# A change to a kernel

A Trainium2 kernel in raw Bass. Each change is traced through the code before it is run; then its result is given, and at the end why.

## The kernel

This version passes the check below.

~~~python
import concourse.bass as bass
from concourse import mybir
from contextlib import ExitStack
BATCH, FEATURES, D = 2048, 27, 128
SMALL_VOCAB = 1000
ONEHOT_TABLES = 11
HALF, TILE = 256, 128
HALVES = BATCH // HALF
FIRST, LAST = 0, HALVES - 1
PAD = 32
GROUP = 4
J = HALF // GROUP
PG = FEATURES - 1
PAIRS = FEATURES * PG // 2
CHUNK_AT = (0, 120, 231, 351)
CHUNKS = tuple(b - a for a, b in zip(CHUNK_AT, CHUNK_AT[1:]))
CHUNK = max(CHUNKS)
H1, H2 = 512, 256
HIGH, LOW = 0, 1
def is_half(i, h):
    return isinstance(i, int) and i == h
def slots(vocabs):
    onehot = [f for f in range(FEATURES) if vocabs[f] == SMALL_VOCAB][:ONEHOT_TABLES]
    gathered = [f for f in range(FEATURES) if f not in onehot]
    return gathered, onehot
def pair_rows(order):
    rows = []
    for f in range(1, FEATURES):
        for g in range(f):
            a, b = max(order[f], order[g]), min(order[f], order[g])
            rows.append(D + a * (a - 1) // 2 + b)
    return rows
def pair_reads():
    reads = []
    for n in range(PG):
        at = n * (n + 1) // 2
        c = [at < edge for edge in CHUNK_AT[1:]].index(True)
        cuts = (0, 16, n + 1) if n + 1 in (17, 19, 23) else (0, n + 1)
        for a, b in zip(cuts, cuts[1:]):
            reads.append((n, c, at - CHUNK_AT[c] + a, a, b))
    return reads
def dlrm_tower(nc, bottom, ids, ids_onehot, tables, w_bottom_a, w_pairs, w_bottom_b, b1, w2, b2, w3, scratch, out):
    fp32, fp32r, i32 = mybir.dt.float32, mybir.dt.float32r, mybir.dt.int32
    ALU = mybir.AluOpType
    ACT = mybir.ActivationFunctionType
    gathered, onehot = slots([t.shape[0] for t in tables])
    NG, NO = len(gathered), len(onehot)
    VB = 8
    VP = SMALL_VOCAB // VB
    VP_A = VP // 16 * 16
    FQ = 4
    TQ = (NG + FQ - 1) // FQ
    RAWS = 5
    units = [tuple(range(q, min(q + 2, NO))) for q in range(0, NO, 2)]
    VS = 2
    parts = [(n, v0) for n in range(len(units)) for v0 in range(0, VB, VS)]
    ID_SLOTS = 3
    HOT_SLOTS = 4
    assert len(units) == 6 and len(parts) % HOT_SLOTS == 0 and TQ == 4 and VP <= 128
    plan = ([("hot", 0), ("hot", 1), ("tile", 0, 0), ("hot", 2), ("tile", 0, 1), ("hot", 3), ("tile", 0, 2), ("hot", 4),
             ("tile", 0, 3), ("hot", 5)] + [("tile", 1, u) for u in range(TQ)])
    BUILDS = len(plan)
    BUILD_BANKS, GRAM_BANKS = 2, 4
    banks = [use[1] % BUILD_BANKS if use[0] == "hot" else
             BUILD_BANKS + use[2] % GRAM_BANKS if use[1] == 0 else (use[2] + len(units)) % BUILD_BANKS for use in plan]
    def bank_slots(u):
        return range(u * FQ, min((u + 1) * FQ, NG))
    def nth(*use):
        return plan.index(use)
    HOTS = len(parts)
    HOTS_INSIDE = HOTS - len(units)
    def parts_of(n):
        return [a for a in range(HOTS) if parts[a][0] == n]
    def ends_unit(a):
        return a == parts_of(parts[a][0])[-1]
    def inside_before(a):
        return len([b for b in range(a) if not ends_unit(b)])
    EARLY = 2
    JT = TILE // GROUP
    DUO = GROUP // 2
    STRIP = DUO * PAD
    GB = JT // 4
    GRAMS = 4
    GM = STRIP + DUO * FEATURES - 1
    EB = JT // 2
    GR = (GROUP - 1) * PAD + PG
    RB = 4
    RG = (PG + RB - 1) // RB
    M1, M2 = H1 // 128, H2 // 128
    reads = pair_reads()
    SOME_READS = 8
    CHUNK_READS = [len([r for r in reads if r[1] == c]) for c in range(3)]
    DENSE = M1 + M2 + 1
    TAIL = RG + 3
    def use_1(i, m):
        return (TAIL if is_half(i, LAST) else 0) + m
    def use_2(i, m):
        return use_1(i, M1 + m)
    def use_y(i):
        return use_1(i, M1 + M2)
    ctx = ExitStack()
    with ctx:
        def sb(name, shape, dt):
            return ctx.enter_context(nc.sbuf_tensor(name, shape, dt))
        def sem(name):
            return ctx.enter_context(nc.semaphore(name))
        KIB = 1024
        arena_at = (nc.sbuf_base + 31) // 32 * 32
        arena = sb("arena", [128, 20 * KIB // 4], fp32)
        weight_arena_at = (nc.sbuf_base + 31) // 32 * 32
        weight_arena = sb("weight_arena", [128, 14 * KIB // 4], fp32)
        def in_arena(name, shape, dt, at):
            return nc.alloc_sbuf_tensor_at(name, shape, dt, offset=arena_at + at)
        def in_weight_arena(name, shape, dt, at):
            return nc.alloc_sbuf_tensor_at(name, shape, dt, offset=weight_arena_at + at)
        raw = in_arena("raw", [128, RAWS, VB * D], fp32, 0)
        gram = in_arena("gram", [GM, 2, DUO, PG, JT], fp32, 0)
        gram_end = in_arena("gram_end", [GR, PG, J], fp32, 0)
        packed = in_arena("packed", [J, GROUP, PAIRS], fp32, 13 * KIB // 2)
        pairX = in_arena("pairX", [CHUNK, 3, HALF], fp32, 13 * KIB)
        h2 = in_arena("h2", [128, M2, HALF], fp32, 16 * KIB)
        y = in_arena("y", [1, HALF], fp32, 18 * KIB)
        w1p_raw = in_weight_arena("w1p_raw", [CHUNK, 3, H1], fp32, 0)
        w1b_raw = in_weight_arena("w1b_raw", [128, H1], fp32, 6 * KIB)
        w1b_more = in_weight_arena("w1b_more", [128, H1], fp32, 12 * KIB)
        pairT = in_weight_arena("pairT", [CHUNK, 2, 3, HALF], fp32r, 0)
        h1 = in_weight_arena("h1", [128, M1, HALF], fp32, 6 * KIB)
        embT = sb("embT", [128, HALF, FEATURES], fp32)
        rows = sb("rows", [128, 2, NG * D], fp32)
        idx = sb("idx", [128, BATCH // TILE, FEATURES], i32)
        table = sb("table", [128, NO, 2, VB * D], fp32r)
        id_raw = sb("id_raw", [128, ID_SLOTS, 2, HALF], i32)
        hot = sb("hot", [128, HOT_SLOTS, VS, 2, HALF], fp32r)
        vocab_i = sb("vocab_i", [128, VB], i32)
        vocab = sb("vocab", [128, VB], fp32)
        ident = sb("ident", [128, 128], fp32)
        bot = sb("bot", [128, HALF], fp32)
        botT = sb("botT", [128, 2, HALF], fp32r)
        w1p = sb("w1p", [CHUNK, 2, 3, H1], fp32r)
        w1b = sb("w1b", [128, 2, H1], fp32r)
        w2s = sb("w2s", [128, M1, H2], fp32)
        w3s = sb("w3s", [128, M2], fp32)
        b1s = sb("b1s", [128, M1], fp32)
        b2s = sb("b2s", [128, M2], fp32)
        ps_build = [ctx.enter_context(nc.psum_tensor(f"ps_build{i}", [128, 512], fp32)) for i in range(BUILD_BANKS)]
        ps_gram = [ctx.enter_context(nc.psum_tensor(f"ps_gram{i}", [128, 1024], fp32)) for i in range(2)]
        ps_dense = [ctx.enter_context(nc.psum_tensor(f"ps_dense{i}", [128, 512], fp32)) for i in range(2)]
        consts_made = sem("consts_made")
        weights_in = sem("weights_in")
        idx_in = [sem(f"idx_in{s}") for s in range(2)]
        rows_in = [[sem(f"rows_in{t}_{u}") for u in range(TQ)] for t in range(2)]
        raw_in = [sem(f"raw_in{s}") for s in range(RAWS)]
        id_in = [sem(f"id_in{s}") for s in range(ID_SLOTS)]
        bot_in = sem("bot_in")
        gram_out = sem("gram_out")
        pairs_in = [sem(f"pairs_in{c}") for c in range(3)]
        table_high = sem("table_high")
        table_low = sem("table_low")
        w1b_added = sem("w1b_added")
        weights_high = sem("weights_high")
        weights_low = sem("weights_low")
        loads_begun = sem("loads_begun")
        gathers_begun = sem("gathers_begun")
        hot_made = sem("hot_made")
        hot_used = sem("hot_used")
        built = sem("built")
        emb_done = sem("emb_done")
        grammed = [sem(f"grammed{b}") for b in range(2)]
        gram_dve = sem("gram_dve")
        gram_act = sem("gram_act")
        densed = sem("densed")
        bot_high = sem("bot_high")
        bot_low = sem("bot_low")
        pair_high = sem("pair_high")
        pair_low = sem("pair_low")
        h1_made = sem("h1_made")
        dense_act = sem("dense_act")
        pack_dve = sem("pack_dve")
        pack_act = sem("pack_act")
        dve_step = sem("dve_step")
        id_shifted = sem("id_shifted")
        out_done = sem("out_done")
        WEIGHT_LOADS = 7
        TILE_OUT = 16 * GROUP
        def gram_piece(t, b):
            src = gram_banks[b][0:GM, 0:GB * DUO * PG].rearrange("p (g c) -> p c g", g=GB)
            return gram[:, t].rearrange("p k n j -> p (k n) j")[:, :, b * GB:(b + 1) * GB], src
        def end_piece(t, b):
            src = gram_banks[2 * t + b][0:GR, 0:EB * PG].rearrange("p (g n) -> p n g", n=PG)
            return gram_end[:, :, t * JT + b * EB:t * JT + (b + 1) * EB], src
        gram_banks = [b[:, h * 512:(h + 1) * 512] for b in ps_gram for h in (0, 1)]
        all_banks = ps_dense + gram_banks + ps_build
        def build_at(s):
            return (ps_build + gram_banks)[banks[s]]
        def dense_at(i, w):
            ring = all_banks if is_half(i, LAST) else ps_dense
            return ring[w % len(ring)]
        def pack_pieces(u):
            for n in range(u * RB, min((u + 1) * RB, PG)):
                f = n + 1
                at = f * (f - 1) // 2
                src = dense_at(LAST, u)[0:J, (n % RB) * 128:(n % RB + 1) * 128]
                yield packed[0:J, :, at:at + f], src.rearrange("p (k g) -> p k g", k=GROUP)[:, :, 0:f]
        block = ctx.enter_context(nc.Block())
        @block.sync
        def _(sp):
            def load_idx(s, t0, t1):
                src = ids.rearrange("(t p) f -> p t f", p=TILE)
                sp.dma_start(idx[:, t0:t1, :], src[:, t0:t1, :]).then_inc(idx_in[s], 16)
            def load_ids(at, n):
                unit = units[n]
                src = ids_onehot[unit[0]:unit[-1] + 1, bass.ds(at, HALF)]
                s = n % ID_SLOTS
                sp.dma_start(id_raw[:, s, 0:len(unit), :],
                             src.unsqueeze(0).broadcast_to([128, len(unit), HALF])).then_inc(id_in[s], 16)
            def load_bottom(at):
                sp.dma_start(bot[:, :], bottom[:, bass.ds(at, HALF)]).then_inc(bot_in, 16)
            def load_table(q):
                src = tables[onehot[q]].rearrange("(p v) d -> p (v d)", v=VB)
                sp.dma_start(raw[0:VP_A, q % RAWS, :], src[0:VP_A, :]).then_inc(raw_in[q % RAWS], 16)
                sp.dma_start(raw[VP_A:VP, q % RAWS, :], src[VP_A:VP, :]).then_inc(raw_in[q % RAWS], 16)
            def store(i, at):
                sp.wait_ge(dense_act, (M2 + 1) * (i + 1))
                sp.sem_inc(loads_begun, 1)
                sp.dma_start(out[bass.ds(at, HALF), :].rearrange("b o -> o b"), y[:, :]).then_inc(out_done, 16)
            def next_ids(i, m, at, n):
                sp.wait_ge(hot_made, HOTS * i + parts_of(m)[-1] + 1)
                sp.sem_inc(loads_begun, 1)
                load_ids(at, n)
            def next_bottom(i, at):
                sp.wait_ge(bot_low, i)
                sp.sem_inc(loads_begun, 1)
                load_bottom(at)
            def write_gram(i, t):
                sp.wait_ge(gram_dve, GRAMS * i + 2 * (t + 1))
                sp.wait_ge(gram_act, GRAMS * i + 2 * (t + 1))
                sp.sem_inc(loads_begun, 1)
                for k in range(GROUP):
                    row = k // DUO * STRIP + k % DUO * FEATURES
                    src = gram[row:row + PG, t, k % DUO, :, :].rearrange("p n j -> p (n j)")
                    sp.dma_start(scratch[t * GROUP + k, :, :, :].rearrange("r n j -> r (n j)"), src).then_inc(gram_out, 16)
            def read_pairs(i, some):
                if 0 in some:
                    sp.wait_ge(gram_out, TILE_OUT * 2 * (i + 1))
                    sp.sem_inc(loads_begun, 1)
                src = scratch.rearrange("g r n j -> r g n j")
                for s in some:
                    n, c, p, a, b = reads[s]
                    sp.dma_start(pairX[p:p + b - a, c, :].rearrange("p (g j) -> p g j", j=JT),
                                 src[a:b, :, n, :]).then_inc(pairs_in[c], 16)
            def half(i, at, more=True):
                next_ids(i, 0, at, 3)
                write_gram(i - 1, 1)
                next_ids(i, 1, at, 4)
                read_pairs(i - 1, range(SOME_READS))
                next_ids(i, 2, at, 5)
                read_pairs(i - 1, range(SOME_READS, len(reads)))
                if more:
                    next_ids(i, 3, at + HALF, 0)
                next_bottom(i, at)
                if more:
                    next_ids(i, 4, at + HALF, 1)
                    next_ids(i, 5, at + HALF, 2)
                    write_gram(i, 0)
                store(i - 1, at - HALF)
            load_idx(0, 0, 1)
            load_ids(0, 0)
            load_table(0)
            load_ids(0, 1)
            load_table(1)
            load_table(2)
            load_ids(0, 2)
            load_table(3)
            load_idx(1, 1, BATCH // TILE)
            load_table(4)
            for q in range(RAWS, NO):
                sp.wait_ge(table_low, q - RAWS + 1)
                sp.sem_inc(loads_begun, 1)
                load_table(q)
                if q == 6:
                    next_ids(0, 0, 0, 3)
                if q == 8:
                    next_ids(0, 1, 0, 4)
                if q == 9:
                    next_ids(0, 2, 0, 5)
            load_bottom(0)
            next_ids(0, 3, HALF, 0)
            next_ids(0, 4, HALF, 1)
            next_ids(0, 5, HALF, 2)
            write_gram(0, 0)
            half(1, HALF)
            with sp.Fori(2, LAST) as i:
                half(i, sp.snap(i * HALF))
            half(LAST, LAST * HALF, False)
            store(LAST, LAST * HALF)
            sp.wait_ge(out_done, 16 * HALVES)
        @block.gpsimd
        def _(pool):
            nc.gpsimd.iota(vocab_i[:, :], pattern=[[1, VB]], base=0, channel_multiplier=VB).then_inc(consts_made, 1)
            nc.gpsimd.memset(ident[:, :], 0.0).then_inc(consts_made, 1)
            pool.wait_ge(consts_made, 2)
            nc.gpsimd.affine_select(out=ident[:, :], in_=ident[:, :], compare_op=ALU.not_equal, fill=1.0, base=0,
                                    pattern=[[-1, 128]], channel_multiplier=1).then_inc(consts_made, 1)
            def gather(i, t):
                for u in range(TQ):
                    if i > 0:
                        pool.wait_ge(built, BUILDS * (i - 1) + nth("tile", t, u) + 1)
                    pool.sem_inc(gathers_begun, 1)
                    for s in bank_slots(u):
                        f = gathered[s]
                        nc.gpsimd.indirect_dma_start(
                            rows[:, t, s * D:(s + 1) * D], None, tables[f],
                            bass.IndirectOffsetOnAxis(idx[:, 2 * i + t, f:f + 1], 0)).then_inc(rows_in[t][u], 16)
            pool.wait_ge(idx_in[0], 16)
            gather(0, 0)
            pool.wait_ge(idx_in[1], 16)
            gather(0, 1)
            for i in range(1, HALVES):
                for t in range(2):
                    gather(i, t)
        @block.vector
        def _(dve):
            def low_part(dst, whole, high):
                return nc.vector.tensor_tensor(dst, whole, high.bitcast(fp32), ALU.subtract)
            def split_table(q):
                dve.wait_ge(table_high, q + 1)
                low_part(table[0:VP, q, LOW, :], raw[0:VP, q % RAWS, :], table[0:VP, q, HIGH, :]).then_inc(table_low, 1)
            def make_hot(i, a):
                n, v0 = parts[a]
                w = len(units[n])
                shifted = id_raw[0:VP, n % ID_SLOTS, 0:w, :].bitcast(fp32)
                if v0 == 0:
                    s = n % ID_SLOTS
                    per_half = len(range(s, len(units), ID_SLOTS))
                    dve.wait_ge(id_in[s], 16 * (per_half * i + n // ID_SLOTS + 1))
                    nc.vector.tensor_scalar(shifted, id_raw[0:VP, n % ID_SLOTS, 0:w, :], vocab[0:VP, 0:1], None,
                                            ALU.subtract).then_inc(id_shifted, 1)
                    dve.wait_ge(id_shifted, len(units) * i + n + 1)
                if a >= HOT_SLOTS or not is_half(i, FIRST):
                    h, used = (i, a - HOT_SLOTS) if a >= HOT_SLOTS else (i - 1, a - HOT_SLOTS + HOTS)
                    if ends_unit(used):
                        dve.wait_ge(built, BUILDS * h + nth("hot", parts[used][0]) + 1)
                    else:
                        dve.wait_ge(hot_used, HOTS_INSIDE * h + inside_before(used) + 1)
                for v in range(VS):
                    last = nc.vector.tensor_scalar(hot[0:VP, a % HOT_SLOTS, v, 0:w, :], shifted, float(v0 + v), None,
                                                   ALU.is_equal)
                last.then_inc(hot_made, 1)
            def empty_gram(i, t):
                if t == 0 and not is_half(i, FIRST):
                    dve.wait_ge(gram_out, TILE_OUT * 2 * i)
                if is_half(i, LAST):
                    dve.wait_ge(grammed[0], GRAMS * LAST + t + 1)
                    nc.vector.tensor_copy(*end_piece(t, 0)).then_inc(gram_dve, 1)
                else:
                    for n in range(2):
                        dve.wait_ge(grammed[0], GRAMS * i + 2 * t + n + 1)
                        nc.vector.tensor_copy(*gram_piece(t, 2 * n + 0)).then_inc(gram_dve, 1)
            def bottom_low(i):
                dve.wait_ge(bot_high, i + 1)
                low_part(botT[:, LOW, :], bot[:, :], botT[:, HIGH, :]).then_inc(bot_low, 1)
            def pairs_low(i, c):
                n = CHUNKS[c]
                dve.wait_ge(pair_high, 3 * i + c + 1)
                whole = dense_at(i, RG + c)[0:n, 0:HALF] if is_half(i, LAST) else pairX[0:n, c, :]
                low_part(pairT[0:n, LOW, c, :], whole, pairT[0:n, HIGH, c, :]).then_inc(pair_low, 1)
            def add_w1b():
                dve.wait_ge(weights_in, 16 * WEIGHT_LOADS)
                nc.vector.tensor_tensor(w1b_raw[:, :], w1b_raw[:, :], w1b_more[:, :], ALU.add).then_inc(w1b_added, 1)
            def split_weights():
                dve.wait_ge(weights_high, 1)
                low_part(w1p[:, LOW, :, :], w1p_raw[:, :, :], w1p[:, HIGH, :, :]).then_inc(weights_low, 1)
                dve.wait_ge(weights_high, 2)
                low_part(w1b[:, LOW, :], w1b_raw[:, :], w1b[:, HIGH, :]).then_inc(weights_low, 1)
            def half(i, more=True):
                for a in range(HOT_SLOTS, HOTS):
                    make_hot(i, a)
                    if a == HOT_SLOTS + 1:
                        bottom_low(i - 1)
                    if is_half(i, FIRST + 1) and a == HOTS - 4:
                        add_w1b()
                if is_half(i, FIRST + 1):
                    split_weights()
                for c in range(3):
                    pairs_low(i - 1, c)
                grams(i, more)
            def grams(i, more=True):
                for t in range(2):
                    empty_gram(i, t)
                    for a in ((0, 1), (2, 3))[t] if more else ():
                        make_hot(i + 1, a)
            dve.wait_ge(consts_made, 1)
            nc.vector.tensor_copy(vocab[:, :], vocab_i[:, :]).then_inc(dve_step, 1)
            dve.wait_ge(dve_step, 1)
            for n, unit in enumerate(units):
                for a in parts_of(n):
                    make_hot(FIRST, a)
                for q in unit:
                    split_table(q)
            grams(FIRST)
            half(1)
            with dve.Fori(2, LAST) as i:
                half(i)
            half(LAST, False)
            bottom_low(LAST)
            for u in range(0, RG, 2):
                dve.wait_ge(densed, DENSE * LAST + u + 1)
                for dst, src in pack_pieces(u):
                    last = nc.vector.tensor_copy(dst, src)
                last.then_inc(pack_dve, 1)
            for c in range(3):
                pairs_low(LAST, c)
        @block.scalar
        def _(act):
            def load_weights():
                for dst, src in ((w1b_raw[:, :], w_bottom_a), (w1b_more[:, :], w_bottom_b),
                                 (w1p_raw[:, :, :], w_pairs.rearrange("(c p) h -> p c h", c=3)),
                                 (w2s[:, :, :], w2.rearrange("(c p) h -> p c h", p=128)),
                                 (w3s[:, :], w3), (b1s[:, :], b1), (b2s[:, :], b2)):
                    act.dma_start(dst, src).then_inc(weights_in, 16)
            def split_table(q):
                act.wait_ge(raw_in[q % RAWS], 32 * (q // RAWS + 1))
                nc.scalar.copy(table[0:VP, q, HIGH, :], raw[0:VP, q % RAWS, :]).then_inc(table_high, 1)
            def split_weights(n):
                if n == 1:
                    act.wait_ge(weights_in, 16 * WEIGHT_LOADS)
                    nc.scalar.copy(w1p[:, HIGH, :, :], w1p_raw[:, :, :]).then_inc(weights_high, 1)
                if n == 3:
                    act.wait_ge(w1b_added, 1)
                    nc.scalar.copy(w1b[:, HIGH, :], w1b_raw[:, :]).then_inc(weights_high, 1)
                if n == 4:
                    act.wait_ge(weights_low, 2)
            def emb_hot(i, p):
                s = nth("hot", p)
                act.wait_ge(built, BUILDS * i + s + 1)
                n = len(units[p])
                src = build_at(s)[:, 0:n * HALF].rearrange("p (q b) -> p b q", q=n)
                f = NG + units[p][0]
                nc.scalar.copy(embT[:, :, f:f + n], src).then_inc(emb_done, 1)
            def emb_tile(i, t, u):
                s = nth("tile", t, u)
                n = len(bank_slots(u))
                act.wait_ge(built, BUILDS * i + s + 1)
                src = build_at(s)[:, 0:n * 128].rearrange("p (f b) -> p b f", f=n)
                nc.scalar.copy(embT[:, t * TILE:(t + 1) * TILE, u * FQ:u * FQ + n], src).then_inc(emb_done, 1)
            def empty_gram(i, t):
                if t == 0 and not is_half(i, FIRST):
                    act.wait_ge(gram_out, TILE_OUT * 2 * i)
                if is_half(i, LAST):
                    act.wait_ge(grammed[1], GRAMS * LAST + t + 1)
                    nc.scalar.copy(*end_piece(t, 1)).then_inc(gram_act, 1)
                else:
                    for n in range(2):
                        act.wait_ge(grammed[1], GRAMS * i + 2 * t + n + 1)
                        nc.scalar.copy(*gram_piece(t, 2 * n + 1)).then_inc(gram_act, 1)
            def bottom_high(i):
                act.wait_ge(bot_in, 16 * (i + 1))
                nc.scalar.copy(botT[:, HIGH, :], bot[:, :]).then_inc(bot_high, 1)
            def pairs_high(i, c):
                n = CHUNKS[c]
                if is_half(i, LAST):
                    act.wait_ge(densed, DENSE * i + RG + c + 1)
                    whole = dense_at(i, RG + c)[0:n, 0:HALF]
                else:
                    act.wait_ge(pairs_in[c], 16 * CHUNK_READS[c] * (i + 1))
                    whole = pairX[0:n, c, :]
                nc.scalar.copy(pairT[0:n, HIGH, c, :], whole).then_inc(pair_high, 1)
            def layer1(i, m):
                w = use_1(i, m)
                act.wait_ge(densed, DENSE * i + w + 1)
                bank = dense_at(i, w)[:, 0:HALF]
                nc.scalar.activation(h1[:, m, :], bank, ACT.Relu, bias=b1s[:, m:m + 1]).then_inc(h1_made, 1)
            def layer2(i, m):
                w = use_2(i, m)
                act.wait_ge(densed, DENSE * i + w + 1)
                nc.scalar.activation(h2[:, m, :], dense_at(i, w)[:, 0:HALF], ACT.Relu,
                                     bias=b2s[:, m:m + 1]).then_inc(dense_act, 1)
            def layer3(i):
                w = use_y(i)
                act.wait_ge(densed, DENSE * i + w + 1)
                if not is_half(i, FIRST):
                    act.wait_ge(out_done, 16 * i)
                bank = dense_at(i, w)[0:1, 0:HALF]
                if is_half(i, LAST):
                    nc.scalar.copy(y[:, :].rearrange("p (j k) -> p k j", k=GROUP),
                                   bank.rearrange("p (k j) -> p k j", k=GROUP)).then_inc(dense_act, 1)
                else:
                    nc.scalar.copy(y[:, :].rearrange("p (t j k) -> p t k j", t=2, k=GROUP),
                                   bank.rearrange("p (t k j) -> p t k j", t=2, k=GROUP)).then_inc(dense_act, 1)
            def features(i, dense=None):
                for use in plan[0:BUILDS - TQ + EARLY]:
                    if use[0] == "hot":
                        emb_hot(i, use[1])
                        if is_half(i, FIRST + 1):
                            split_weights(use[1])
                    else:
                        emb_tile(i, use[1], use[2])
                    if use == ("hot", 0) and dense is not None:
                        bottom_high(dense)
            def first_tile(i, dense=None):
                if dense is not None:
                    for c in range(3):
                        pairs_high(dense, c)
                empty_gram(i, 0)
            def second_rows(i, dense=None):
                if dense is not None:
                    layer1(dense, 0)
                    layer1(dense, 1)
                emb_tile(i, 1, 2)
                if dense is not None:
                    layer1(dense, 2)
                    layer1(dense, 3)
                    layer2(dense, 0)
                    layer2(dense, 1)
                emb_tile(i, 1, 3)
                if dense is not None:
                    layer3(dense)
            def half(i, dense):
                features(i, dense)
                first_tile(i, dense)
                second_rows(i, dense)
                empty_gram(i, 1)
            for q in range(4):
                split_table(q)
            emb_hot(FIRST, 0)
            split_table(4)
            split_table(5)
            emb_hot(FIRST, 1)
            emb_tile(FIRST, 0, 0)
            split_table(6)
            split_table(7)
            emb_hot(FIRST, 2)
            emb_tile(FIRST, 0, 1)
            split_table(8)
            split_table(9)
            load_weights()
            emb_hot(FIRST, 3)
            emb_tile(FIRST, 0, 2)
            split_table(10)
            emb_hot(FIRST, 4)
            emb_tile(FIRST, 0, 3)
            emb_hot(FIRST, 5)
            for u in range(EARLY):
                emb_tile(FIRST, 1, u)
            first_tile(FIRST)
            second_rows(FIRST)
            empty_gram(FIRST, 1)
            half(1, 0)
            with act.Fori(2, LAST) as i:
                half(i, i - 1)
            half(LAST, LAST - 1)
            bottom_high(LAST)
            for u in range(1, RG, 2):
                act.wait_ge(densed, DENSE * LAST + u + 1)
                for dst, src in pack_pieces(u):
                    last = nc.scalar.copy(dst, src)
                last.then_inc(pack_act, 1)
            for c in range(3):
                pairs_high(LAST, c)
            for m in range(M1):
                layer1(LAST, m)
            for m in range(M2):
                layer2(LAST, m)
            layer3(LAST)
        @block.tensor
        def _(pe):
            def build_bank(i, s):
                same = [n for n in range(BUILDS) if banks[n] == banks[s]]
                if s > same[0]:
                    pe.wait_ge(emb_done, BUILDS * i + same[same.index(s) - 1] + 1)
                elif not is_half(i, FIRST):
                    pe.wait_ge(emb_done, BUILDS * (i - 1) + same[-1] + 1)
                    if banks[s] >= BUILD_BANKS:
                        pe.wait_ge(gram_dve, GRAMS * i)
                        pe.wait_ge(gram_act, GRAMS * i)
                return build_at(s)
            def dense_bank(i, w):
                if is_half(i, LAST):
                    freed = w - len(all_banks)
                    if w == 0:
                        pe.wait_ge(dense_act, (M2 + 1) * i)
                    if 0 <= freed < RG:
                        pe.wait_ge(pack_act if freed % 2 else pack_dve, freed // 2 + 1)
                    elif RG <= freed < TAIL:
                        pe.wait_ge(pair_low, 3 * i + freed - RG + 1)
                elif w < 2:
                    if not is_half(i, FIRST):
                        pe.wait_ge(dense_act, (M2 + 1) * i - w)
                elif w < 2 + M1:
                    pe.wait_ge(h1_made, M1 * i + w - 1)
                else:
                    pe.wait_ge(dense_act, (M2 + 1) * i + 1)
                return dense_at(i, w)
            def onehot_unit(i, n):
                s = nth("hot", n)
                bank = build_bank(i, s)
                for a in parts_of(n):
                    v0 = parts[a][1]
                    if is_half(i, FIRST) and v0 == 0:
                        pe.wait_ge(table_low, units[n][-1] + 1)
                    pe.wait_ge(hot_made, HOTS * i + a + 1)
                    for q in range(len(units[n])):
                        for v in range(VS):
                            row = (v0 + v) * D
                            for bits in (HIGH, LOW):
                                last = nc.tensor.matmul(bank[:, q * HALF:(q + 1) * HALF],
                                                        table[0:VP, units[n][q], bits, row:row + D],
                                                        hot[0:VP, a % HOT_SLOTS, v, q, :],
                                                        start=(v0 == v == q == bits == 0),
                                                        stop=(v0 == VB - VS and v == VS - 1 and bits == LOW),
                                                        skip_group_check=True)
                    last.then_inc(built if ends_unit(a) else hot_used, 1)
            def transpose_tile(i, t, u):
                pe.wait_ge(rows_in[t][u], 16 * len(bank_slots(u)) * (i + 1))
                bank = build_bank(i, nth("tile", t, u))
                for f, s in enumerate(bank_slots(u)):
                    last = nc.tensor.transpose(bank[:, f * 128:(f + 1) * 128], rows[:, t, s * D:(s + 1) * D], ident[:, :])
                last.then_inc(built, 1)
            def pair_products(i, t):
                pe.wait_ge(emb_done, BUILDS * i + (BUILDS if t else BUILDS - TQ))
                for b in range(4):
                    if t == 1 and b % 2 == 0:
                        pe.wait_ge(gram_dve, GRAMS * i + b // 2 + 1)
                    if t == 1 and b % 2 == 1:
                        pe.wait_ge(gram_act, GRAMS * i + b // 2 + 1)
                    for g in range(GB):
                        for q in range(2):
                            at = t * TILE + (b * GB + g) * GROUP + q * DUO
                            x = embT[:, at:at + DUO, :]
                            last = nc.tensor.matmul(
                                gram_banks[b][STRIP * q:STRIP * q + GM - STRIP, g * DUO * PG:(g + 1) * DUO * PG],
                                x.rearrange("p k g -> p (k g)")[:, 0:GM - STRIP], x[:, :, 1:FEATURES],
                                start=True, stop=True, tile_position=(0, STRIP * q))
                    last.then_inc(grammed[b % 2], 1)
            def end_products(t):
                pe.wait_ge(emb_done, BUILDS * LAST + (BUILDS if t else BUILDS - TQ))
                for b in range(2):
                    for g in range(EB):
                        for k in range(GROUP):
                            x = embT[:, t * TILE + (b * EB + g) * GROUP + k, :]
                            last = nc.tensor.matmul(gram_banks[2 * t + b][PAD * k:PAD * k + PG, g * PG:(g + 1) * PG],
                                                    x[:, 0:PG], x[:, 1:FEATURES], start=True, stop=True,
                                                    tile_position=(0, PAD * k))
                    last.then_inc(grammed[b], 1)
            def split_product(bank, w, x, first=False, end=False):
                for m, (a, b) in enumerate(((HIGH, HIGH), (HIGH, LOW), (LOW, HIGH))):
                    last = nc.tensor.matmul(bank, w(a), x(b), start=(first and m == 0), stop=(end and m == 2))
                return last
            def layer1_bottom(i, m):
                if m == 0:
                    pe.wait_ge(bot_low, i + 1)
                if m == 0 and is_half(i, FIRST):
                    pe.wait_ge(weights_low, 2)
                split_product(dense_bank(i, use_1(i, m))[:, 0:HALF], lambda a: w1b[:, a, m * 128:(m + 1) * 128],
                              lambda b: botT[:, b, :], first=True)
            def layer1_pairs(i, m):
                for c in range(3):
                    n = CHUNKS[c]
                    if m == 0:
                        pe.wait_ge(pair_low, 3 * i + c + 1)
                    last = split_product(dense_at(i, use_1(i, m))[:, 0:HALF],
                                         lambda a: w1p[0:n, a, c, m * 128:(m + 1) * 128],
                                         lambda b: pairT[0:n, b, c, :], end=(c == 2))
                last.then_inc(densed, 1)
            def layer2(i, m, chunks=range(M1)):
                w = use_2(i, m)
                bank = dense_bank(i, w) if 0 in chunks else dense_at(i, w)
                cols = slice(m * 128, (m + 1) * 128)
                for c in chunks:
                    if m == 0:
                        pe.wait_ge(h1_made, M1 * i + c + 1)
                    last = nc.tensor.matmul(bank[:, 0:HALF], w2s[:, c, cols], h1[:, c, :], start=(c == 0), stop=(c == M1 - 1))
                if M1 - 1 in chunks:
                    last.then_inc(densed, 1)
            def layer3(i):
                bank = dense_bank(i, use_y(i))
                for c in range(M2):
                    pe.wait_ge(dense_act, (M2 + 1) * i + c + 1)
                    last = nc.tensor.matmul(bank[0:1, 0:HALF], w3s[:, c:c + 1], h2[:, c, :],
                                            start=(c == 0), stop=(c == M2 - 1))
                last.then_inc(densed, 1)
            def relayout():
                pe.wait_ge(gram_dve, GRAMS * LAST + 2)
                pe.wait_ge(gram_act, GRAMS * LAST + 2)
                for u in range(RG):
                    bank = dense_bank(LAST, u)
                    for n in range(u * RB, min((u + 1) * RB, PG)):
                        last = nc.tensor.transpose(bank[0:J, (n % RB) * 128:(n % RB) * 128 + GR], gram_end[0:GR, n, :],
                                                   ident[0:GR, 0:GR])
                    last.then_inc(densed, 1)
            def pairs_back():
                pe.wait_ge(pack_dve, (RG + 1) // 2)
                pe.wait_ge(pack_act, RG // 2)
                for c in range(3):
                    bank = dense_bank(LAST, RG + c)
                    for k in range(GROUP):
                        last = nc.tensor.transpose(bank[0:CHUNKS[c], k * J:(k + 1) * J],
                                                   packed[0:J, k, CHUNK_AT[c]:CHUNK_AT[c + 1]], ident[0:J, 0:J])
                    last.then_inc(densed, 1)
            def features(i):
                for use in plan[0:BUILDS - TQ + EARLY]:
                    if use[0] == "hot":
                        onehot_unit(i, use[1])
                    else:
                        transpose_tile(i, use[1], use[2])
            def first_tile(i):
                if is_half(i, LAST):
                    end_products(0)
                else:
                    pair_products(i, 0)
            def second_rows(i, dense=None):
                if dense is not None:
                    for m in (0, 1):
                        layer1_bottom(dense, m)
                        layer1_pairs(dense, m)
                transpose_tile(i, 1, 2)
                if dense is not None:
                    for m in (2, 3):
                        layer1_bottom(dense, m)
                        layer1_pairs(dense, m)
                    for m in range(M2):
                        layer2(dense, m)
                transpose_tile(i, 1, 3)
                if dense is not None:
                    layer3(dense)
            def second_tile(i):
                if is_half(i, LAST):
                    end_products(1)
                else:
                    pair_products(i, 1)
            def half(i, dense):
                features(i)
                first_tile(i)
                second_rows(i, dense)
                second_tile(i)
            pe.wait_ge(consts_made, 3)
            features(FIRST)
            first_tile(FIRST)
            second_rows(FIRST)
            second_tile(FIRST)
            half(1, 0)
            with pe.Fori(2, LAST) as i:
                half(i, i - 1)
            half(LAST, LAST - 1)
            relayout()
            pairs_back()
            for m in range(M1):
                layer1_bottom(LAST, m)
            for m in range(M1):
                layer1_pairs(LAST, m)
            for chunks in (range(M1 - 1), [M1 - 1]):
                for m in range(M2):
                    layer2(LAST, m, chunks)
            layer3(LAST)
def kernel(**inputs):
    import numpy as _np
    import concourse.bacc as _bacc
    from concourse import mybir as _mybir
    from concourse.bass_utils import run_bass_kernel_spmd as _run
    nc = _bacc.Bacc("TRN2", target_bir_lowering=False, num_devices=1, dynamic_dma_scratch_size=4096)
    tables = [_np.asarray(inputs[f"tbl_{f}"]) for f in range(FEATURES)]
    ids = _np.asarray(inputs["ids"])
    w1 = _np.asarray(inputs["W_top1"])
    gathered, onehot = slots([t.shape[0] for t in tables])
    bottom = _np.asarray(inputs["r_bottom_mlp_out"])
    by_tile = bottom.reshape(2 * HALVES, TILE // GROUP, GROUP, D).transpose(3, 0, 2, 1).reshape(D, BATCH)
    by_half = bottom.reshape(HALVES, J, GROUP, D).transpose(3, 0, 2, 1).reshape(D, BATCH)
    w_pairs = _np.zeros((3, CHUNK, H1), w1.dtype)
    for c in range(3):
        w_pairs[c, 0:CHUNKS[c]] = w1[pair_rows(gathered + onehot)[CHUNK_AT[c]:CHUNK_AT[c + 1]]]
    layouts = {
        "bottom": _np.concatenate([by_tile[:, 0:LAST * HALF], by_half[:, LAST * HALF:]], axis=1),
        "ids": ids,
        "ids_onehot": ids[:, onehot].T,
        "w_bottom_a": w1[0:D],
        "w_pairs": w_pairs.reshape(3 * CHUNK, H1),
        "w_bottom_b": w1[D + PAIRS:],
        "b1": _np.asarray(inputs["b_top1"]).reshape(H1 // 128, 128).T,
        "w2": _np.asarray(inputs["W_top2"]),
        "b2": _np.asarray(inputs["b_top2"]).reshape(H2 // 128, 128).T,
        "w3": _np.asarray(inputs["W_top3"]).reshape(H2 // 128, 128).T,
    }
    arrays, args = {}, {}
    def operand(name, a):
        a = _np.ascontiguousarray(a)
        arrays[name + "_dram"] = a
        return nc.dram_tensor(name + "_dram", a.shape, _mybir.dt.from_np(a.dtype), kind="ExternalInput").ap()
    for name, a in layouts.items():
        args[name] = operand(name, a)
    args["tables"] = [operand(f"tbl_{f}", t) for f, t in enumerate(tables)]
    args["scratch"] = nc.dram_tensor("gram_dram", (2 * GROUP, PG, PG, TILE // GROUP), _mybir.dt.float32, kind="Internal").ap()
    args["out"] = nc.dram_tensor("y_dram", (BATCH, 1), _mybir.dt.float32, kind="ExternalOutput").ap()
    dlrm_tower(nc, **args)
    r = _run(nc, [arrays], core_ids=[0])
    return r.results[0]["y_dram"]
~~~

## The check

Each version is built for the chip and then run in the instruction-level simulator with its race detector on. The run must end, and the outputs must be finite and agree with the reference within bounds. A version can fail by a data race, a semaphore race, a deadlock, NaN or inf, wrong values, a read of memory that it has not written, or a refusal by the build. The simulator fills memory that was never written with NaN and refuses most reads of bytes that still belong to an earlier tile.

## Change 1, to the kernel above

~~~diff
--- before.py
+++ after.py
@@ -3,7 +3,7 @@
 from contextlib import ExitStack
 BATCH, FEATURES, D = 2048, 27, 128
 SMALL_VOCAB = 1000
-ONEHOT_TABLES = 11
+ONEHOT_TABLES = 12
 HALF, TILE = 256, 128
 HALVES = BATCH // HALF
 FIRST, LAST = 0, HALVES - 1
@@ -537,6 +537,7 @@
             emb_hot(FIRST, 3)
             emb_tile(FIRST, 0, 2)
             split_table(10)
+            split_table(11)
             emb_hot(FIRST, 4)
             emb_tile(FIRST, 0, 3)
             emb_hot(FIRST, 5)
~~~

### Trace

1. Hunk 1: `ONEHOT_TABLES` 11 to 12. It touches `NO`, `NG`, the last unit, `table`, `rows`, `raw` reuse, `raw_in[1]`, the `table_high`/`table_low` counts, `embT` columns, `ids_onehot` and the weight row order. Hunk 2: ACT gains `split_table(11)` before `emb_hot(FIRST, 4)`, touching `raw` slot 1 and `table[.., 11, HIGH]`.

2. Shapes. Given at least twelve 1000-row tables, NO = 12 and NG = 15. Units are (0,1)..(10,11), so six; parts = 24, and 24 % 4 = 0; TQ = (15+3)//4 = 4. The assert holds. The input tables are not printed; the slice `[:ONEHOT_TABLES]` acts as a cap, which suggests more exist but does not prove it. With only 11, index 11 would exceed `table`.

3. Does SBUF still fit? `table` grows by 8192 B and `rows` shrinks by 1024 B. Bytes: arena 20480, weight_arena 14336 (34816), embT 27648 (62464), rows 15360 (77824), idx 1728 (79552), table 98304 (177856), id_raw 6144 (184000), hot 16384 (200384), vocab pair 64 (200448), ident 512 (200960), bot 1024 (201984), botT 2048 (204032), w1p 12288 (216320), w1b 4096 (220416), w2s 4096 (224512), three small ones padded to 32 (224608). The Trainium skill's SBUF page gives 224 KiB active less the descriptor scratch. Here `dynamic_dma_scratch_size=4096`, leaving 225280. Headroom is 672 B, out of which any small builder constants must come. The old total, 217440, already exceeded 208 KiB, so the smaller scratch does count. It fits, narrowly.

4. Raw slot for table 11: 11 % 5 = 1, shared with 1 and 6. SP runs `for q in range(RAWS, NO)` to q = 11 and waits `table_low` >= 7, which is table 6's low split. That split waited `table_high` >= 7, so both readers of slot 1 are done. `raw_in[1]` was waited to 64 by then; the new load brings 96, and ACT waits 32*(2+1) = 96. Each wait demands all increments issued so far, so no partial count can meet it.

5. Can ACT's early wait for table 11 close a cycle? It needs SP to reach q = 11. Before that SP needs hot_made 4, 8 and 12 at q = 6, 8, 9, then table_low 6 and 7. Low 7 follows unit 3's hots on DVE. Their slots are released by unit 2 on PE, whose bank was drained by `emb_hot(FIRST, 0)`. Ids for unit 3 are loaded at q = 6. ACT has already made high 7 and passed `emb_hot(FIRST, 3)`, so nothing depends on its later copies. DVE's unit 5 then splits 10 and 11; PE waits `units[5][-1] + 1` = 12, and DVE reaches exactly 12. No cycle.

6. Arena overlay: `gram` is 2*2*26*32*4 = 13312 B at 0, over slot 1 (4 to 8 KiB). Could ACT write gram while DVE reads raw table 11? ACT waits `grammed[1]`; the PE products follow unit 5's wait for table_low 12. DVE's gram write follows ACT's high split through table_high and grammed. Closed. None of the weight loads goes to this arena.

7. Unit 5 in PSUM: columns 0:512 of `ps_build[1]`, exactly one 2 KiB bank. Only the first matmul starts; q = 1 finds cleared bits and overwrites, as the Trainium skill's PSUM page describes. `emb_hot` copies n = 2 to columns 25:27, which completes 27. Operands are 125 partitions in SBUF, fp32r on both sides.

8. Ids: `load_ids` for n = 5 takes rows 10:12 and fills both id rows; `make_hot` uses w = 2, so the second hot row is written before PE reads it. The first-half, loop and last-half counts depend on 24 parts, unchanged.

9. Tile u = 3: slots 12..14, three gathers, PE waits 48*(i+1), and ACT writes columns 12:15. Every gathered row has a writer. `build_bank` choices remain the same.

10. Values: `pair_rows(gathered + onehot)` and `ids[:, onehot]` recompute from the new order, matching the embT order. The bottom weights do not depend on it.

11. Forecast: a pass. The riskiest new access is table 11's load over raw slot 1, closed by `sp.wait_ge(table_low, q - RAWS + 1)` at 7. The remaining doubts are the 672 B of SBUF headroom and the unprinted table sizes.

Verdict before the run: it passes the check (chance of passing: 83 in 100).

### Result

The version read memory that it had not written, or went out of bounds.

~~~text
RuntimeError: Attempt to read data for psum tensor ps_gram1 (id: 4) accessed memory that's partially uninitialized
~~~

## Trying a fix

The message names `ps_gram1`, which holds `gram_banks[2]` and `gram_banks[3]`, and says a read covers some elements never written. `gram_piece` reads partitions 0:117 and columns 0:8*2*26 = 0:416. `pair_products` writes only partitions 0:53 and 64:117, so 53:64 keep what an earlier tile's transposes left. Tile (0, 3) is built in `gram_banks[3]`. With `ONEHOT_TABLES` at 12, NG is 15, `bank_slots(3)` falls from four slots to three, and the transposes write columns 0:384. Columns 384:416 of partitions 53:64 are never written when ACT copies `gram_piece(0, 3)`. `end_piece` also reads 416 columns across gaps. A repair must write those columns before the products. Filling the tile's fourth block in `transpose_tile` covers both readers without altering a copy or a semaphore count.

~~~diff
--- before.py
+++ after.py
@@ -615,5 +615,6 @@
                 pe.wait_ge(rows_in[t][u], 16 * len(bank_slots(u)) * (i + 1))
                 bank = build_bank(i, nth("tile", t, u))
-                for f, s in enumerate(bank_slots(u)):
+                for f in range(FQ):
+                    s = min(u * FQ + f, NG - 1)
                     last = nc.tensor.transpose(bank[:, f * 128:(f + 1) * 128], rows[:, t, s * D:(s + 1) * D], ident[:, :])
                 last.then_inc(built, 1)
~~~

Every tile now fills columns 0:512 on 128 partitions, so the gaps hold finite data under both gram readers. The fourth block repeats slot 14, whose gather the existing wait covers, and `emb_tile` still copies three blocks. `built` rises once, after the extra transpose, and `build_bank` already protects the whole bank. No count or space total changes. What remains is a second fault in later halves, which the early stop could have hidden; that seems unlikely. Chance of passing: 92 in 100.

The patched version passed the check.

The pass confirms that the filled fourth block ends the refused read, and that the check finds no second fault behind it; the patched version was not run on a chip. The try's "A repair must write those columns before the products" is too strict: copies in `gram_piece` limited to the product rows 0:53 and 64:117, together with copies in `end_piece` limited to its own product rows, would not have read the gap at all. It cures the fault by writing the missing bytes and adds no wait. It gives up 16 extra transposes, one for each short tile. Eight of them, for tile (1, 3), go to `ps_build[1]`, where `emb_tile` reads just the three real blocks.

## Why change 1 failed

The deciding rule is the checker's: each byte that an engine's copy reads must have been written. Before the change the four-slot tile supplied the gap bytes by accident.

`write_gram` sends no gap row, so the reported read is harmless on a chip. In the last half `relayout` feeds rows 58:64 to a transpose. The Trainium skill's PSUM page says earlier kernels' contents persist; whether a stale NaN there would spread is not settled.

The trace in hindsight. Step 9 went wrong by omission. It noted "Tile u = 3: slots 12..14, three gathers" and then said "Every gathered row has a writer". That tested the SBUF rows and weighed the shorter transpose against its own reader, `emb_tile`, alone.

The bank has a second reader. `banks` gives `("tile", 0, 3)` the value 5, so `build_at` returns the bank that `gram_piece` later reads. Setting 3*128 against `GB * DUO * PG`, and the product rows against `0:GM`, would have shown the 11-row hole.

Step 7 checked only the one-hot bank, and step 6 followed `gram` as an SBUF overlay without asking which PSUM bytes its copy reads. The byte total of step 3 recounts to 224608 and the order arguments of steps 4 and 5 hold; they were not where the risk lay. Step 11 named table 11's load as the riskiest access, and its remaining doubts left out the PSUM read.

To carry over. When a change shortens a write into a reused PSUM bank or SBUF buffer, compare the rows and columns that all its writers together still fill with every later reader's full rectangle, including padding rows whose values are discarded.
